# Re-timing the attention-output stores on the SP queue and the drain steps of the software-pipelined front section

A Trainium2 kernel in raw Bass, reviewed for correctness before it was run.

## The reference

~~~python
import numpy as np
import jax
import jax.numpy as jnp
def _softmax(x, axis=-1):
    return jax.nn.softmax(x, axis=axis)
def _gelu(x):
    return jax.nn.gelu(x, approximate=True)
def _silu(x):
    return jax.nn.silu(x)
def _sigmoid(x):
    return jax.nn.sigmoid(x)
def _layernorm(x, axis=-1, eps=1e-05):
    m = jnp.mean(x, axis=axis, keepdims=True)
    v = jnp.var(x, axis=axis, keepdims=True)
    return (x - m) / jnp.sqrt(v + eps)
def _scatter_add(tgt, idx, src, axis=0):
    return tgt.at[idx].add(src)
def _segment_sum(src, seg, n):
    return jax.ops.segment_sum(src, seg, n)
kernel_name = 'mk_adaln_ffn_d2_seqx_r8_19e266'
def setup_inputs(seed: int=0):
    np.random.seed(seed)
    _w = jnp.asarray
    def _rec_inputs():
        import jax
        import jax.numpy as jnp
        _rk = jax.random.key(seed)
        x = 7.22e-05 + 1 * jax.random.normal(jax.random.fold_in(_rk, 1), (16, 128, 128), jnp.float32)
        _lenS = 128 - jax.random.randint(jax.random.fold_in(_rk, 7), (16,), 0, max(1, 128 // 4) + 1, jnp.int32)
        _lenS2 = 128 - jax.random.randint(jax.random.fold_in(_rk, 8), (16,), 0, max(1, 128 // 4) + 1, jnp.int32)
        fside_BxSxS_0 = 4.13588e-05 + 0.999923 * jax.random.normal(jax.random.fold_in(_rk, 11), (16, 128, 128), jnp.float32)
        itok_B_18_1004 = jax.random.randint(jax.random.fold_in(_rk, 12), (16,), 18, 1005, jnp.int32)
        itok_B_0_2 = jax.random.randint(jax.random.fold_in(_rk, 13), (16,), 0, 3, jnp.int32)
        return (x, fside_BxSxS_0, itok_B_18_1004, itok_B_0_2)
    x, fside_BxSxS_0, itok_B_18_1004, itok_B_0_2 = _rec_inputs()
    def _L0_cond_setup():
        import jax, jax.numpy as jnp
        import numpy as np
        B, L1, L2, DIN, DOUT, H = (8, 128, 128, 128, 128, 16)
        DH = DOUT // H
        SCALE = 1.0 / np.sqrt(DH).astype(np.float32)
        key = jax.random.key(seed)
        ks = jax.random.split(key, 13)
        s = 0.02
        return {'seq1': jax.random.normal(ks[0], (B, L1, DIN), jnp.float32), 'seq2': jax.random.normal(ks[1], (B, L2, DIN), jnp.float32), 'seq_len1': jax.random.randint(ks[2], (B,), 1, L1 + 1, jnp.int32), 'Wq': jax.random.normal(ks[3], (DIN, DOUT), jnp.float32) * s, 'bq': jnp.zeros((DOUT,), jnp.float32), 'Wk': jax.random.normal(ks[4], (DIN, DOUT), jnp.float32) * s, 'bk': jnp.zeros((DOUT,), jnp.float32), 'Wv': jax.random.normal(ks[5], (DIN, DOUT), jnp.float32) * s, 'bv': jnp.zeros((DOUT,), jnp.float32), 'Wo': jax.random.normal(ks[6], (DOUT, DOUT), jnp.float32) * s, 'bo': jnp.zeros((DOUT,), jnp.float32), 'b_prev': jax.random.normal(ks[7], (1, 1, DIN), jnp.float32) * s, 'b_self': jax.random.normal(ks[8], (1, 1, DIN), jnp.float32) * s}
    _L0_cond_all = _L0_cond_setup()
    _L0_cond_in = {k: v for k, v in _L0_cond_all.items() if k in ('Wq', 'bq', 'Wk', 'bk', 'Wv', 'bv', 'Wo', 'bo', 'b_prev', 'b_self')}
    del _L0_cond_all
    def _L0_ffn_setup():
        import jax, jax.numpy as jnp
        import numpy as np
        from jax import lax
        D_MODEL = 128
        D_FF = 512
        NUM_EXPERTS = 24
        TOP_K = 2
        key = jax.random.key(seed)
        ks = jax.random.split(key, 7)
        s1 = 1.0 / np.sqrt(D_MODEL)
        s2 = 1.0 / np.sqrt(D_FF)
        x = jax.random.normal(ks[0], (2, 128, D_MODEL), dtype=jnp.float32)
        gate_w = jax.random.uniform(ks[1], (D_MODEL, NUM_EXPERTS), jnp.float32, -s1, s1)
        gate_b = jax.random.uniform(ks[2], (NUM_EXPERTS,), jnp.float32, -s1, s1)
        w1 = jax.random.uniform(ks[3], (NUM_EXPERTS, D_MODEL, D_FF), jnp.float32, -s1, s1)
        b1 = jax.random.uniform(ks[4], (NUM_EXPERTS, D_FF), jnp.float32, -s1, s1)
        w2 = jax.random.uniform(ks[5], (NUM_EXPERTS, D_FF, D_MODEL), jnp.float32, -s2, s2)
        b2 = jax.random.uniform(ks[6], (NUM_EXPERTS, D_MODEL), jnp.float32, -s2, s2)
        return {'x': x, 'gate_w': gate_w, 'gate_b': gate_b, 'w1': w1, 'b1': b1, 'w2': w2, 'b2': b2}
    _L0_ffn_all = _L0_ffn_setup()
    _L0_ffn_in = {k: v for k, v in _L0_ffn_all.items() if k in ('gate_w', 'gate_b', 'w1', 'b1', 'w2', 'b2')}
    del _L0_ffn_all
    def _L1_cond_setup():
        import jax, jax.numpy as jnp
        import numpy as np
        NEG_INF = -1e+30
        key = jax.random.key(seed)
        k1, k2, k3, k4, k5 = jax.random.split(key, 5)
        B, S, D, A = (16, 128, 128, 32)
        hidden = jax.random.normal(k1, (B, S, D), dtype=jnp.float32)
        W1 = jax.random.normal(k2, (D, A), dtype=jnp.float32) / np.sqrt(D)
        b1 = jax.random.normal(k3, (A,), dtype=jnp.float32) * 0.01
        v = jax.random.normal(k4, (A,), dtype=jnp.float32) / np.sqrt(A)
        prompt_type_ids = jax.random.randint(k5, (B,), 0, 3, dtype=jnp.int32)
        return {'hidden': hidden, 'W1': W1, 'b1': b1, 'v': v, 'prompt_type_ids': prompt_type_ids}
    _L1_cond_all = _L1_cond_setup()
    _L1_cond_in = {k: v for k, v in _L1_cond_all.items() if k in ('W1', 'b1', 'v')}
    del _L1_cond_all
    def _L1_ffn_setup():
        import jax, jax.numpy as jnp
        import numpy as np
        B, S, D = (1, 256, 128)
        E, K, F = (8, 2, 176)
        NS = 2
        SCALE = 2.5
        def _swiglu_mlp(x, wg, wu, wd):
            return jax.nn.silu(x @ wg) * (x @ wu) @ wd
        key = jax.random.key(seed)
        ks = jax.random.split(key, 8)
        s = 0.02
        return {'hidden_states': jax.random.normal(ks[0], (B, S, D), jnp.float32), 'gate_w': jax.random.normal(ks[1], (E, D), jnp.float32) * s, 'w_gate': jax.random.normal(ks[2], (E, D, F), jnp.float32) * s, 'w_up': jax.random.normal(ks[3], (E, D, F), jnp.float32) * s, 'w_down': jax.random.normal(ks[4], (E, F, D), jnp.float32) * s, 'sw_gate': jax.random.normal(ks[5], (D, F * NS), jnp.float32) * s, 'sw_up': jax.random.normal(ks[6], (D, F * NS), jnp.float32) * s, 'sw_down': jax.random.normal(ks[7], (F * NS, D), jnp.float32) * s}
    _L1_ffn_all = _L1_ffn_setup()
    _L1_ffn_in = {k: v for k, v in _L1_ffn_all.items() if k in ('gate_w', 'w_gate', 'w_up', 'w_down', 'sw_gate', 'sw_up', 'sw_down')}
    del _L1_ffn_all
    return {'x': x, 'fside_BxSxS_0': fside_BxSxS_0, 'itok_B_18_1004': itok_B_18_1004, 'itok_B_0_2': itok_B_0_2, 'L0_cond_Wq': _L0_cond_in['Wq'], 'L0_cond_bq': _L0_cond_in['bq'], 'L0_cond_Wk': _L0_cond_in['Wk'], 'L0_cond_bk': _L0_cond_in['bk'], 'L0_cond_Wv': _L0_cond_in['Wv'], 'L0_cond_bv': _L0_cond_in['bv'], 'L0_cond_Wo': _L0_cond_in['Wo'], 'L0_cond_bo': _L0_cond_in['bo'], 'L0_cond_b_prev': _L0_cond_in['b_prev'], 'L0_cond_b_self': _L0_cond_in['b_self'], 'L0_ffn_gate_w': _L0_ffn_in['gate_w'], 'L0_ffn_gate_b': _L0_ffn_in['gate_b'], 'L0_ffn_w1': _L0_ffn_in['w1'], 'L0_ffn_b1': _L0_ffn_in['b1'], 'L0_ffn_w2': _L0_ffn_in['w2'], 'L0_ffn_b2': _L0_ffn_in['b2'], 'L1_cond_W1': _L1_cond_in['W1'], 'L1_cond_b1': _L1_cond_in['b1'], 'L1_cond_v': _L1_cond_in['v'], 'L1_ffn_gate_w': _L1_ffn_in['gate_w'], 'L1_ffn_w_gate': _L1_ffn_in['w_gate'], 'L1_ffn_w_up': _L1_ffn_in['w_up'], 'L1_ffn_w_down': _L1_ffn_in['w_down'], 'L1_ffn_sw_gate': _L1_ffn_in['sw_gate'], 'L1_ffn_sw_up': _L1_ffn_in['sw_up'], 'L1_ffn_sw_down': _L1_ffn_in['sw_down']}
def reference(x, fside_BxSxS_0, itok_B_18_1004, itok_B_0_2, L0_cond_Wq, L0_cond_bq, L0_cond_Wk, L0_cond_bk, L0_cond_Wv, L0_cond_bv, L0_cond_Wo, L0_cond_bo, L0_cond_b_prev, L0_cond_b_self, L0_ffn_gate_w, L0_ffn_gate_b, L0_ffn_w1, L0_ffn_b1, L0_ffn_w2, L0_ffn_b2, L1_cond_W1, L1_cond_b1, L1_cond_v, L1_ffn_gate_w, L1_ffn_w_gate, L1_ffn_w_up, L1_ffn_w_down, L1_ffn_sw_gate, L1_ffn_sw_up, L1_ffn_sw_down):
    import jax
    import jax.numpy as jnp
    def _L0_cond_ref(seq1, seq2, seq_len1, Wq, bq, Wk, bk, Wv, bv, Wo, bo, b_prev, b_self):
        import jax, jax.numpy as jnp
        import numpy as np
        B, L1, L2, DIN, DOUT, H = (8, 128, 128, 128, 128, 16)
        DH = DOUT // H
        SCALE = 1.0 / np.sqrt(DH).astype(np.float32)
        b, l1, _ = seq1.shape
        l2 = seq2.shape[1]
        query = seq2 + b_self
        key = jnp.concatenate([seq1 + b_prev, seq2 + b_self], 1)
        value = jnp.concatenate([seq1, seq2], 1)
        q = (query @ Wq + bq).reshape(b, l2, H, DH).transpose(0, 2, 1, 3)
        k = (key @ Wk + bk).reshape(b, l1 + l2, H, DH).transpose(0, 2, 1, 3)
        v = (value @ Wv + bv).reshape(b, l1 + l2, H, DH).transpose(0, 2, 1, 3)
        score_prev = jnp.einsum('bhqd,bhkd->bhqk', q, k[:, :, :l1]) * SCALE
        score_self = (q * k[:, :, l1:]).sum(-1, keepdims=True) * SCALE
        mask = jnp.arange(l1)[None, :] < seq_len1[:, None]
        score_prev = jnp.where(mask[:, None, None, :], score_prev, -jnp.inf)
        score = jnp.concatenate([score_prev, score_self], -1)
        weights = jax.nn.softmax(score, axis=-1)
        attn = jnp.einsum('bhqk,bhkd->bhqd', weights[..., :-1], v[:, :, :l1])
        attn = attn + weights[..., -1:] * v[:, :, l1:]
        attn = attn.transpose(0, 2, 1, 3).reshape(b, l2, H * DH)
        return attn @ Wo + bo
    def _L0_ffn_ref(x, gate_w, gate_b, w1, b1, w2, b2):
        import jax, jax.numpy as jnp
        import numpy as np
        from jax import lax
        D_MODEL = 128
        D_FF = 512
        NUM_EXPERTS = 24
        TOP_K = 2
        gate_scores = jnp.einsum('bsd,de->bse', x, gate_w) + gate_b
        topk_val, topk_idx = lax.top_k(gate_scores, TOP_K)
        sparse_gates = jax.nn.softmax(topk_val, axis=-1)
        combine = jnp.sum(jax.nn.one_hot(topk_idx, NUM_EXPERTS, dtype=x.dtype) * sparse_gates[..., None], axis=-2)
        h = jax.nn.gelu(jnp.einsum('bsd,edf->besf', x, w1) + b1[None, :, None, :], approximate=False)
        y = jnp.einsum('besf,efd->besd', h, w2) + b2[None, :, None, :]
        out = jnp.einsum('bse,besd->bsd', combine, y)
        return out + x
    def _L1_cond_ref(hidden, W1, b1, v, prompt_type_ids):
        import jax, jax.numpy as jnp
        import numpy as np
        NEG_INF = -1e+30
        B, S, D = hidden.shape
        attn_in = jnp.tanh(jnp.einsum('bsd,da->bsa', hidden, W1) + b1)
        scores = jnp.einsum('bsa,a->bs', attn_in, v)
        idx = jnp.arange(S)
        j = idx[:, None]
        l = idx[None, :]
        prefix_m = l <= j
        postfix_m = l >= j
        cloze_m = l != j
        pt = prompt_type_ids[:, None, None]
        mask = jnp.where(pt == 0, prefix_m[None], jnp.where(pt == 1, postfix_m[None], cloze_m[None]))
        masked_scores = jnp.where(mask, scores[:, None, :], NEG_INF)
        p = jax.nn.softmax(masked_scores, axis=-1)
        cnt = jnp.sum(mask, axis=-1).astype(hidden.dtype)
        pooled = jnp.einsum('bjl,bld->bjd', p, hidden) / cnt[..., None]
        return pooled
    def _L1_ffn_ref(hidden_states, gate_w, w_gate, w_up, w_down, sw_gate, sw_up, sw_down):
        import jax, jax.numpy as jnp
        import numpy as np
        B, S, D = (1, 256, 128)
        E, K, F = (8, 2, 176)
        NS = 2
        SCALE = 2.5
        def _swiglu_mlp(x, wg, wu, wd):
            return jax.nn.silu(x @ wg) * (x @ wu) @ wd
        identity = hidden_states
        x = hidden_states.reshape(-1, hidden_states.shape[-1])
        T = x.shape[0]
        logits = x.astype(jnp.float32) @ gate_w.astype(jnp.float32).T
        scores = jax.nn.softmax(logits, axis=-1)
        topk_w, topk_i = jax.lax.top_k(scores, K)
        topk_w = topk_w / (topk_w.sum(-1, keepdims=True) + 1e-20) * SCALE
        combine = jnp.zeros((T, E), jnp.float32).at[jnp.arange(T)[:, None], topk_i].set(topk_w)
        g = jax.nn.silu(jnp.einsum('td,edf->etf', x, w_gate)) * jnp.einsum('td,edf->etf', x, w_up)
        expert_out = jnp.einsum('etf,efd->etd', g, w_down)
        y = jnp.einsum('te,etd->td', combine, expert_out).astype(x.dtype)
        y = y.reshape(identity.shape)
        return y + _swiglu_mlp(identity, sw_gate, sw_up, sw_down)
    x = x + _L0_ffn_ref(_L0_cond_ref(x, fside_BxSxS_0, itok_B_18_1004, L0_cond_Wq, L0_cond_bq, L0_cond_Wk, L0_cond_bk, L0_cond_Wv, L0_cond_bv, L0_cond_Wo, L0_cond_bo, L0_cond_b_prev, L0_cond_b_self), L0_ffn_gate_w, L0_ffn_gate_b, L0_ffn_w1, L0_ffn_b1, L0_ffn_w2, L0_ffn_b2)
    x = x + _L1_ffn_ref(_L1_cond_ref(x, L1_cond_W1, L1_cond_b1, L1_cond_v, itok_B_0_2), L1_ffn_gate_w, L1_ffn_w_gate, L1_ffn_w_up, L1_ffn_w_down, L1_ffn_sw_gate, L1_ffn_sw_up, L1_ffn_sw_down)
    return x
_drawn_inputs = setup_inputs
def setup_inputs(seed=0):
    import zlib
    import numpy as np
    out = dict(_drawn_inputs(seed))
    spreads = {'L0_cond_bq': (0.0, 0.8),
     'L0_cond_bk': (0.0, 2.0),
     'L0_cond_bv': (0.0, 0.1),
     'L0_cond_bo': (0.0, 0.1)}
    factors = {'fside_BxSxS_0': 8.0,
     'L0_cond_Wq': 8.0,
     'L0_cond_Wk': 8.0,
     'L0_cond_Wv': 6.225,
     'L0_cond_b_prev': 8.0,
     'L0_cond_b_self': 8.0,
     'L0_ffn_gate_b': 3.371,
     'L0_ffn_w1': 4.445,
     'L0_ffn_b1': 5.646,
     'L0_ffn_w2': 3.397,
     'L0_ffn_b2': 8.826,
     'L1_cond_W1': 8.0,
     'L1_cond_b1': 200.0,
     'L1_cond_v': 8.0,
     'L1_ffn_gate_w': 8.0,
     'L1_ffn_w_gate': 8.0,
     'L1_ffn_w_up': 8.0,
     'L1_ffn_w_down': 8.0,
     'L1_ffn_sw_gate': 8.0,
     'L1_ffn_sw_up': 8.0,
     'L1_ffn_sw_down': 8.0}
    for name, (base, spread) in spreads.items():
        noise = np.random.default_rng([zlib.crc32(name.encode()), seed]).standard_normal(out[name].shape)
        drawn = base * np.exp(spread * noise) if base else spread * noise
        out[name] = jnp.asarray(drawn.astype(out[name].dtype))
    for name, factor in factors.items():
        out[name] = (out[name] * factor).astype(out[name].dtype)
    return out
~~~

## The kernel before

This version deadlocked:

~~~text
DeadlockException: Deadlock detected!
simulate(): machine quiescent with 11 timeline(s) still parked — deadlock:
  core 0 I-111: parked on SemWait { wait: SyncWait { sync_type: semaphore, id: 144, ant_name: Some("a_ready"), wait_mode: sem_ge_imm, wait_value: Some(3), wait_reg: None }, receive_overhead_ns: 0 }
  core 0 I-1174: parked on SemWait { wait: SyncWait { sync_type: semaphore, id: 151, ant_name: Some("slots_ready"), wait_mode: sem_ge_imm, wait_value: Some(2), wait_reg: None }, receive_overhead_ns: 8 }
  core 0 I-2274: parked on DeviceAcquire { device: Engine { engine: PE, component: WAIT_STAGE }, role: OTHER, parts: DeviceParts { mask: 65535, mode: 0 } }
  core 0 I-2274: parked on SemWait { wait: SyncWait { sync_type: semaphore, id: 109, ant_name: Some("s_in0"), wait_mode: sem_ge_imm, wait_value: Some(128), wait_reg: None }, receive_overhead_ns: 29 }
  core 0 I-2275: parked on DeviceAcquire { device: Engine { engine: PE, component: WAIT_STAGE }, role: OTHER, parts: DeviceParts { mask: 65535, mode: 0 } }
  core 0 I-2277: parked on DeviceAcquire { device: Engine { engine: PE, component: WAIT_STAGE }, role: OTHER, parts: DeviceParts { mask: 65535, mode: 0 } }
  core 0 I-5148: parked on SemWait { wait: SyncWait { sync_type: semaphore, id: 119, ant_name: Some("x_in_ps"), wait_mode: sem_ge_imm, wait_value: Some(7), wait_reg: None }, receive_overhead_ns: 4 }
[cut]
~~~

Parts that the change does not touch are left out, as marked.

~~~python
from contextlib import ExitStack
import concourse.bass as bass
from concourse import mybir
ALU = mybir.AluOpType
ACT = mybir.ActivationFunctionType
AX_X = mybir.AxisListType.X
F32 = mybir.dt.float32
BF16 = mybir.dt.bfloat16
I32 = mybir.dt.int32
U32 = mybir.dt.uint32
P = 128
B = 16
H = 16
DH = P // H
NG, NJ = 4, 4
SCALE = float(DH) ** -0.5
BIG = 1.0e30
E0, F0 = 24, 512
C0 = F0 // P
RUNS = B + 1
REGION = RUNS * P
RING = 4
PAD_TILES = RING - 1
ZERO_TILES = 12
MIN_TILES = B * P * 2 // P
MAX_TILES = B * P * 2 // P + E0 + PAD_TILES + 1
YROWS = MAX_TILES * P
E1, F1 = 8, 176
FS = 2 * F1
FR = F1 - P
NSH = [(0, 128), (128, 128), (256, 96)]
NS1 = len(NSH)
RW = P + 2
TILES1 = B * P * 2 // P + E1
RING1 = 10
FILL_TILES = 14
FILLS = 10
XS_TILES = FILLS * FILL_TILES
YS1 = B * P * 2
A1 = 32
ROUTE_SCALE = 2.5
BLK = 4
NB = B // BLK
W = BLK * P
def attention_moe_kernel(nc, a, out, at_dram, ids_dram, ys_dram, xs1_dram, ys1_dram):
    ctx = ExitStack()
    with ctx:
        def sb(name, shape, dt=F32):
            return ctx.enter_context(nc.sbuf_tensor(name, shape, dt))
        def bank(name):
            return ctx.enter_context(nc.psum_tensor(name, [P, 512], F32))
        def sem(name):
            return ctx.enter_context(nc.semaphore(name))
# ... lines 54 to 129 left out
        aT = [sb(f"aT{i}", [P, P]) for i in range(2)]
        a_all = sb("a_all", [P, B, P])
        lg = sb("lg", [P, E0])
        top8 = sb("top8", [P, 8])
# ... lines 134 to 268 left out
        aT_ready = sem("aT_ready")
        a_ready = sem("a_ready")
        a_stored = sem("a_stored")
        tok_next = sem("tok_next")
        listed = sem("listed")
# ... lines 274 to 293 left out
        table_ready = sem("table_ready")
        table_in_ps = sem("table_in_ps")
        plan_ready = sem("plan_ready")
        gap_exp = sem("gap_exp")
        yslot_ready = sem("yslot_ready")
        biases_in = sem("biases_in")
        w2_in = sem("w2_in")
        tile_in = [sem(f"tile_in{r}") for r in ring]
        xT_in_ps = sem("xT_in_ps")
        xT_ready = sem("xT_ready")
        hid_in_ps = sem("hid_in_ps")
        gelu_done = sem("gelu_done")
        y_in_ps = sem("y_in_ps")
        y_ready = sem("y_ready")
        y_out = [sem(f"y_out{r}") for r in ring]
        gathered = [sem(f"gathered{i}") for i in range(2)]
        xr_in = [sem(f"xr_in{i}") for i in range(2)]
        x2_ready = sem("x2_ready")
        f_pe = sem("f_pe")
        f_act = sem("f_act")
        f_dve = sem("f_dve")
        b_pe = sem("b_pe")
        b_act = sem("b_act")
        b_dve = sem("b_dve")
        gu_in_ps = sem("gu_in_ps")
        silu_done = sem("silu_done")
        hsh_ready = sem("hsh_ready")
        out_acc = sem("out_acc")
        shared_in = sem("shared_in")
        filled = sem("filled")
        ht1_zero = sem("ht1_zero")
        rows_sent = sem("rows_sent")
        plan1_ready = sem("plan1_ready")
        xt1_in = [sem(f"xt1_in{r}") for r in range(RING1)]
        xT1_in_ps = sem("xT1_in_ps")
        xT1_ready = sem("xT1_ready")
        gu1_in_ps = sem("gu1_in_ps")
        silu1_done = sem("silu1_done")
        ht1_ready = sem("ht1_ready")
        hT1_in_ps = sem("hT1_in_ps")
        hT1_ready = sem("hT1_ready")
        y1_in_ps = sem("y1_in_ps")
        yb1_ready = sem("yb1_ready")
        y1_sent = [sem(f"y1_sent{r}") for r in range(RING1)]
        yy_in = [sem(f"yy_in{k}") for k in range(NB)]
        ob_ready = sem("ob_ready")
        ob_out = [sem(f"ob_out{i}") for i in range(2)]
        psT = banks[0:2]
        psA = banks[2:4]
        psY, psZ, psX, psO = banks[4:8]
        ps_ks, ps_k = psY[:, 0:P], psY[:, P:2 * P]
        OW = H * (DH + 1)
        ps_o, ps_self = psY[:, 0:OW], psY[:, OW:OW + H]
        ps_rank, ps_tot = (psY[:, OW + H + E0 * k:OW + H + E0 * (k + 1)] for k in range(2))
        ps_a, ps_lg = psY[:, 208:208 + P], psY[:, 336:336 + E0]
        ps_v, ps_vs, ps_q = (psZ[:, i * P:(i + 1) * P] for i in range(3))
        ps_xf, ps_att, ps_aT = psX[:, 0:256], psX[:, 256:384], psX[:, 384:512]
        FIRST_CONSTS = 8
        CONSTS = 18
        ALL_CONSTS = CONSTS + 20
        CHAIN_TYPES = 13
        STEPS = B + 6
        STORES = B + 3
        FRONT_PE, FRONT_ACT, BACK_PE, BACK_ACT, BACK_DVE = 3, 3, 5, 4, 5
        LEAD = 8
        LOADS = 6
        def pipeline(eng, step):
            for i in range(LEAD):
                step(i, i % 2, i // 2)
            with eng.Fori(LEAD // 2, B // 2) as n:
                for p in range(2):
                    step(2 * n + p, p, n)
            for i in range(B, STEPS):
                step(i, i % 2, i // 2)
        def known(i):
            return type(i) is int
        def active(i, lag):
            return not known(i) or 0 <= i - lag < B
        def upto(v):
            return min(v, B) if known(v) else v
        def atleast(eng, s, v):
            if not known(v) or v > 0:
                eng.wait_ge(s, v)
        def carry(eng):
            eng.sem_inc(carried, 1)
        block = ctx.enter_context(nc.Block())
        @block.sync
        def _(sp):
            def load(i, p, n):
                if known(i) and i >= B:
                    return
                if not known(i) or i >= 2:
                    sp.wait_ge(x_in_ps, i - 1)
                sp.dma_start(xin[p][:, :], a["x"][bass.ds(i, 1)].rearrange("o t d -> (o t) d")).then_inc(s_in[p], 16)
                sp.dma_start(fin[p][:, :], a["fside_BxSxS_0"][bass.ds(i, 1)].rearrange("o t d -> (o t) d")).then_inc(s_in[p], 16)
            load(0, 0, 0)
            for dst, name in ((wq, "Wq"), (wk, "Wk")):
                sp.dma_start(dst[:, :], a[f"L0_cond_{name}"]).then_inc(w_att, 16)
            for n, ap in enumerate((a["L0_cond_b_prev"].rearrange("a b d -> d (a b)"),
                                    a["L0_cond_b_self"].rearrange("a b d -> d (a b)"),
                                    a["L0_cond_bk"].unsqueeze(1), a["L0_cond_bq"].unsqueeze(1))):
                sp.dma_start(cols[:, n:n + 1], ap).then_inc(w_att, 16)
            sp.dma_start(lens_i[:, :], a["itok_B_18_1004"].unsqueeze(0).broadcast_to([P, B])).then_inc(w_att, 16)
            sp.dma_start(wv[:, :], a["L0_cond_Wv"]).then_inc(w_att, 16)
            load(1, 1, 0)
            sp.dma_start(types_i[:, :], a["itok_B_0_2"].unsqueeze(0).broadcast_to([P, B])).then_inc(w_rest, 16)
            sp.dma_start(wo[:, :], a["L0_cond_Wo"]).then_inc(w_rest, 16)
            sp.dma_start(cols[:, 6:7], a["L0_cond_bv"].unsqueeze(1)).then_inc(w_rest, 16)
            sp.dma_start(cols[:, 4:5], a["L0_cond_bo"].unsqueeze(1)).then_inc(w_rest, 16)
            sp.dma_start(cols[0:A1, 5:6], a["L1_cond_b1"].unsqueeze(1)).then_inc(w_rest, 16)
            for dst, ap, n in ((boB, a["L0_cond_bo"], P), (gate0bB, a["L0_ffn_gate_b"], E0)):
                sp.dma_start(dst[:, :], ap.unsqueeze(0).broadcast_to([P, n])).then_inc(w_rest, 16)
            sp.dma_start(gate0[:, :], a["L0_ffn_gate_w"]).then_inc(w_rest, 16)
            sp.wait_ge(pool_const, FIRST_CONSTS)
            for part in range(RUNS * E0 // (P // 2)):
                sp.dma_start(ids_dram[(P // 2) * part:(P // 2) * (part + 1), :], zrow[0:P // 2, :]).then_inc(listed, 16)
            sp.dma_start(ids_dram[(P // 2) * (part + 1):, :], zrow[0:RUNS * E0 % (P // 2), :]).then_inc(listed, 16)
            for i in range(2, LOADS):
                load(i, i % 2, i // 2)
            sp.dma_start(w1c[:, :], a["L1_cond_W1"]).then_inc(w_l1, 16)
            sp.dma_start(vcol[:, :], a["L1_cond_v"].unsqueeze(1)).then_inc(w_l1, 16)
            sp.dma_start(gate1[:, :], a["L1_ffn_gate_w"]).then_inc(w_l1, 16)
            sp.dma_start(wgu1[:, :, 0:F1], a["L1_ffn_w_gate"].rearrange("e d f -> d e f")).then_inc(w_l1, 16)
            sp.dma_start(wgu1[:, :, F1:2 * F1], a["L1_ffn_w_up"].rearrange("e d f -> d e f")).then_inc(w_l1, 16)
            sp.dma_start(wda1[:, :, :], a["L1_ffn_w_down"].rearrange("e f d -> f e d")[0:P]).then_inc(w_l1, 16)
            sp.dma_start(wdb1[:, :, :], a["L1_ffn_w_down"].rearrange("e f d -> f e d")[P:F1]).then_inc(w_l1, 16)
            sp.dma_start(wsg[:, :], a["L1_ffn_sw_gate"]).then_inc(w_l1, 16)
            sp.dma_start(wsu[:, :], a["L1_ffn_sw_up"]).then_inc(w_l1, 16)
            for c, (f, m) in enumerate(NSH):
                sp.dma_start(wsd[0:m, c, :], a["L1_ffn_sw_down"][f:f + m, :]).then_inc(w_l1, 16)
            def store(i):
                sp.wait_ge(a_ready, i - 2)
                sp.dma_start(at_dram[bass.ds(i - 3, 1)].rearrange("o t d -> (o t) d"),
                             a_all[:, bass.ds(i - 3, 1), :].rearrange("p o d -> p (o d)")).then_inc(a_stored, 16)
            def keep_w2(e):
                for k in range(2):
                    sp.dma_start(w2_all[:, bass.ds(e + k, 1), :].rearrange("p o f -> p (o f)"),
                                 a["L0_ffn_w2"][bass.ds(e + k, 1)].rearrange("o p f -> (o p) f")).then_inc(w2_in, 16)
            for i in range(3, LOADS):
                store(i)
                if i >= 4:
                    keep_w2(2 * (i - 4))
            sp.dma_start(b2_all, a["L0_ffn_b2"].unsqueeze(0).broadcast_to([P, E0, P])).then_inc(biases_in, 16)
            sp.wait_ge(pool_const, ALL_CONSTS)
            xs1_t = xs1_dram.rearrange("(g m p) d -> g p m d", p=P, m=FILL_TILES)
            with sp.Fori(LOADS // 2, B // 2) as n:
                for p in range(2):
                    load(2 * n + p, p, n)
                    store(2 * n + p)
                    keep_w2(4 * n + (2 * p - 8))
                    sp.dma_start(xs1_t[bass.ds(2 * n + (p - LOADS), 1)].rearrange("o p m d -> (o p) m d"),
                                 fill[:, :].unsqueeze(1).broadcast_to([P, FILL_TILES, RW])).then_inc(filled, 16)
            ys_t = ys_dram.rearrange("(j p) d -> p j d", p=P)
            for i in range(B, STORES):
                store(i)
                for j in range((i - B) * ZERO_TILES, MAX_TILES, (STORES - B) * ZERO_TILES):
                    sp.dma_start(ys_t[:, j:j + ZERO_TILES, :], zrow[:, :].unsqueeze(1).broadcast_to([P, ZERO_TILES, P])).then_inc(zeroed, 16)
            sp.wait_ge(plan_ready, 1)
            nl = sp.value_load(rounds[0:1, 0:1], min_val=MIN_TILES // RING - 1, max_val=MAX_TILES // RING - 1)
            w1_d = a["L0_ffn_w1"]
            def load_tile(j, r, wait):
                if wait is not None:
                    sp.wait_ge(gelu_done, C0 * wait)
                e = sp.value_load(table_i[0:1, bass.ds(j, 1)], min_val=0, max_val=E0 - 1)
                sp.dma_start(w1[r][:, :], w1_d[bass.ds(e, 1)].rearrange("o d f -> (o d) f")).then_inc(tile_in[r], 16)
            for r in ring:
                load_tile(r, r, None)
            with sp.Fori(1, nl + 1) as n:
                for r in ring:
                    load_tile(RING * n + r, r, RING * n + (r - RING + 1))
            for k in range(NB):
                if k >= 2:
                    sp.wait_ge(x2_ready, k - 1)
                sp.dma_start(xr[k % 2][:, :, :], a["x"][BLK * k:BLK * (k + 1)].rearrange("b t d -> t b d")).then_inc(xr_in[k % 2], 16)
            sp.wait_ge(plan1_ready, 1)
            sp.wait_ge(filled, 16 * FILLS)
            sp.wait_ge(rows_sent, 16 * 2 * B)
            xs1_j = xs1_dram.rearrange("(m p) d -> m p d", p=P)
            for j in range(TILES1):
                r, n = j % RING1, j // RING1
                if n > 0:
                    sp.wait_ge(y1_sent[r], 16 * n)
                m = sp.value_load(place1[0:1, j:j + 1], min_val=0, max_val=XS_TILES - 1)
                sp.dma_start(xt1[r][:, :], xs1_j[bass.ds(m, 1)].rearrange("o p d -> (o p) d")).then_inc(xt1_in[r], 16)
            for r in range(RING1):
                sp.wait_ge(y1_sent[r], 16 * (TILES1 // RING1))
            ys1_t = ys1_dram.rearrange("(b t k) d -> t b k d", t=P, k=2)
            for k in range(NB):
                sp.dma_start(yy[k], ys1_t[:, BLK * k:BLK * (k + 1), :, :]).then_inc(yy_in[k], 16)
            for k in range(NB):
                sp.wait_ge(ob_ready, k + 1)
                sp.dma_start(out[BLK * k:BLK * (k + 1)].rearrange("b t d -> t b d"), ob[k % 2][:, :, :]).then_inc(ob_out[k % 2], 16)
            for p in range(2):
                sp.wait_ge(ob_out[p], 16 * (NB // 2))
        @block.gpsimd
        def _(pool):
            g = nc.gpsimd
            def select(t, op, pattern, base, mult, fill):
                return g.affine_select(out=t, in_=t, compare_op=op, fill=fill, base=base, pattern=pattern,
                                       channel_multiplier=mult)
            steps = [0]
            def done(ins):
                steps[0] += 1
                ins.then_inc(pool_const, 1)
                pool.wait_ge(pool_const, steps[0])
            done(g.memset(ident[:, :], 0.0))
            done(select(ident[:, :], ALU.not_equal, [[-1, P]], 0, 1, 1.0))
            done(g.memset(ind[:, :], SCALE))
            done(select(ind[:, :], ALU.is_ge, [[-DH, H]], 0, 1, 0.0))
            done(select(ind[:, :], ALU.is_ge, [[DH, H]], DH - 1, -1, 0.0))
            done(g.iota(iota_p[:, :], pattern=[[0, 1]], base=0, channel_multiplier=1, allow_small_or_imprecise_dtypes=True))
            done(g.iota(iota_k[:, :], pattern=[[1, P]], base=0, channel_multiplier=0, allow_small_or_imprecise_dtypes=True))
            done(g.memset(zrow[:, :], 0.0))
            assert steps[0] == FIRST_CONSTS
            done(g.tensor_copy(identb[:, :], ident[:, :]))
            done(g.memset(onesb[:, :], 1.0))
            done(g.memset(before[:, :], 1.0))
            done(select(before[:, :], ALU.is_gt, [[1, P]], 0, -1, 0.0))
# ... lines 512 to 571 left out
            def gather_tile(j, r, wait):
                if wait is not None:
                    pool.wait_ge(xT_in_ps, wait)
                g.tensor_copy(row_r[r][:, :], tile_rows[:, bass.ds(j, 1)]).then_inc(copied, 1)
                pool.wait_ge(copied, j + 1)
                carry(pool)
                g.indirect_dma_start(xt[r][:, :], None, at_dram.rearrange("b t d -> (b t) d"),
                                     bass.IndirectOffsetOnAxis(ap=row_r[r][:, 0:1], axis=0)).then_inc(xt_in[r], 16)
            pool.wait_ge(rows_ready, 1)
            pool.wait_ge(a_stored, 16 * B)
            for r in ring:
                gather_tile(r, r, None)
            nl = pool.value_load(rounds[0:1, 0:1], min_val=MIN_TILES // RING - 1, max_val=MAX_TILES // RING - 1)
            with pool.Fori(1, nl + 1) as n:
                for r in ring:
# ... lines 587 to 623 left out
        def _(pe):
# ... lines 625 to 629 left out
            def scores(i, p, j):
# ... lines 631 to 636 left out
                if j % 2 == 0:
                    atleast(pe, sub_done, 2 * b + j // 2)
                else:
                    atleast(pe, exp_done, 4 * b + (j - 1))
                pe.matmul(psA[j % 2][:, :], qexp[p][:, j, :], kexp[p].rearrange("p g k -> p (g k)"), start=True, stop=True).then_inc(a_in_ps, 1)
            def turned_weights(i, g, lag):
                if not active(i, lag):
                    return
                b = i - lag
                pe.wait_ge(exp_done, 4 * b + (g + 1))
                atleast(pe, pT_ready, 4 * b + (g - 1))
                for j in range(NJ):
                    m = pe.transpose(psT[g % 2][:, j * P:(j + 1) * P], ps[g % 2][:, j, :], ident[:, :])
                m.then_inc(pT_in_ps, 1)
            def weighted_values(i, q, g, lag):
                if not active(i, lag):
                    return
                b = i - lag
                pe.wait_ge(pT_ready, 4 * b + (g + 1))
                if g == 0:
                    pe.wait_ge(v_ready, b + 1)
                    atleast(pe, oT_ready, b)
                for t in range(NG):
                    m = pe.matmul(psO[32 * t:32 * (t + 1), g * P:(g + 1) * P], v32[q][:, NJ * t + g, :],
                                  pT[g % 2][:, t * P:(t + 1) * P], start=True, stop=True)
                m.then_inc(pv_done, 1)
            def step(i, p, n):
                scores(i, p, 0)
                turned_weights(i, 3, 3)
                weighted_values(i, 1 - p, 2, 3)
                if active(i, 4):
                    pe.wait_ge(att_ready, i - 3)
                    if active(i, 1):
                        pe.wait_ge(x_read, i)
                    atleast(pe, aT_ready, i - 4)
                    pe.transpose(ps_att, att[p][:, :], ident[:, :]).then_inc(att_in_ps, 1)
                if active(i, 1):
                    pe.wait_ge(x_read, i)
                    atleast(pe, v_ready, i - 1)
                    pe.matmul(ps_v, xfT[1 - p][:, 0:P], wv[:, :], start=True, stop=True)
                    pe.matmul(ps_vs, xfT[1 - p][:, P:2 * P], wv[:, :], start=True, stop=True).then_inc(z_in_ps, 1)
                scores(i, p, 1)
                turned_weights(i, 0, 2)
                weighted_values(i, 1 - p, 3, 3)
                if active(i, 1):
                    if known(i) and i == 1:
                        pe.wait_ge(cb_ready, 1)
                    atleast(pe, a_ready, i - 4)
                    atleast(pe, mid_read, i - 1)
                    pe.matmul(ps_q, wq[:, :], xfT[1 - p][:, P:2 * P], start=True, stop=True)
                    pe.matmul(ps_k, wk[:, :], xfT[1 - p][:, 0:P], start=True, stop=True)
                    pe.matmul(ps_ks, wk[:, :], xfT[1 - p][:, P:2 * P], start=True, stop=True).then_inc(kqv_in_ps, 1)
                if active(i, 4):
                    if known(i) and i == 4:
                        pe.wait_ge(w_rest, 16 * 8)
                    pe.wait_ge(attT_ready, i - 3)
                    pe.matmul(ps_aT, wo[:, :], attT[p][:, :], start=True, stop=True).then_inc(aT_in_ps, 1)
                scores(i, p, 2)
                turned_weights(i, 1, 2)
                weighted_values(i, p, 0, 2)
                if active(i, 1):
                    pe.wait_ge(prod_ready, i)
                else:
                    atleast(pe, a_ready, i - 4)
                m = None
                if active(i, 3):
                    pe.wait_ge(oT_ready, i - 2)
                    o = ps_o.rearrange("p (t g c) -> p g t c", t=NG, g=NJ)
                    for g in range(NJ):
                        m = pe.matmul(o[:, g, :, :], oT[:, g * P:(g + 1) * P],
                                      ident[:, :].rearrange("p (t c) -> p t c", t=NG)[:, :, 0:DH + 1], start=True, stop=True)
                if active(i, 5):
                    if known(i) and i == 5:
                        pe.wait_ge(pool_const, CONSTS)
                    pe.wait_ge(picks_ready, i - 4)
                    pe.matmul(ps_rank, before[:, :], picked[1 - p][:, :], start=True, stop=True)
                    m = pe.matmul(ps_tot, onesb[:, :], picked[1 - p][:, :], start=True, stop=True)
                if active(i, 1):
                    m = pe.matmul(ps_self, prod[:, :], ind[:, :], start=True, stop=True)
                if m is not None:
                    m.then_inc(mid_in_ps, 1)
                scores(i, p, 3)
                turned_weights(i, 2, 2)
                weighted_values(i, p, 1, 2)
                if active(i, 0):
                    atleast(pe, aT_ready, i - 3)
                    pe.wait_ge(s_in[p], 32 * (n + 1))
                    pe.transpose(ps_xf[:, 0:P], xin[p][:, :], ident[:, :])
                    pe.transpose(ps_xf[:, P:2 * P], fin[p][:, :], ident[:, :]).then_inc(x_in_ps, 1)
                if active(i, 4):
                    pe.wait_ge(mid_read, i)
                    pe.wait_ge(aT_ready, i - 3)
                    pe.matmul(ps_a, attT[p][:, :], wo[:, :], start=True, stop=True)
                    pe.matmul(ps_lg, aT[p][:, :], gate0[:, :], start=True, stop=True).then_inc(y_in_ps, 1)
            pipeline(pe, step)
            pe.wait_ge(table_ready, 1)
            pe.wait_ge(mid_read, B + 4)
            pe.wait_ge(a_ready, B)
            pe.transpose(psY[0:1, 0:P], table[:, 0:1], ident[:, :]).then_inc(table_in_ps, 1)
            pe.wait_ge(aT_ready, B)
            pe.wait_ge(rows_in, 16)
            pe.transpose(psX[:, 0:P], tile_ids[:, :], ident[:, :]).then_inc(rows_in_ps, 1)
            pe.wait_ge(v_ready, B)
            pe.wait_ge(w_l1, 16 * 12)
            pe.transpose(psZ[:, 0:E1], gate1[:, :], ident[0:E1, 0:E1]).then_inc(gT_in_ps, 1)
            pe.wait_ge(plan_ready, 1)
            nl = pe.value_load(rounds[0:1, 0:1], min_val=MIN_TILES // RING - 1, max_val=MAX_TILES // RING - 1)
            def transpose_tile(j, r, n):
                pe.wait_ge(xt_in[r], 16 * (n + 1))
                pe.transpose(banks[4 + r % 2][:, 0:P], xt[r][:, :], ident[:, :]).then_inc(xT_in_ps, 1)
            def up(j, r, n, first):
                pe.wait_ge(tile_in[r], 16 * (n + 1))
                pe.wait_ge(xT_ready, j + 1)
                for c in range(C0):
                    if not first or r > 0:
                        pe.wait_ge(gelu_done, C0 * (j - 1) + (c + 1))
                    pe.matmul(banks[c][:, 0:P], w1[r][:, c * P:(c + 1) * P], xT[r % 2][:, :], start=True, stop=True).then_inc(hid_in_ps, 1)
            def down(j, r):
                e = pe.value_load(table_i[0:1, bass.ds(j, 1)], min_val=0, max_val=E0 - 1)
                for c in range(C0):
                    pe.wait_ge(gelu_done, C0 * j + (c + 1))
                    m = pe.matmul(banks[6 + r % 2][:, 0:P], hT[r % 2][:, c, :],
                                  w2_all[:, bass.ds(e, 1), c * P:(c + 1) * P].rearrange("p o d -> p (o d)"), start=(c == 0), stop=(c == C0 - 1))
                m.then_inc(t_in_ps, 1)
            def round_of_tiles(n, first):
# ... lines 762 to 829 left out
            def shared(k, c):
                n = NS1 * k + c
                f, m = NSH[c]
                up, down = (banks[2], banks[3]) if c != 1 else (pc[k % 2], pd[k % 2])
                if c == 1:
                    if k + 2 < NB:
                        pe.wait_ge(f_dve, k + 3)
                elif n > 0:
                    pe.wait_ge(hsh_ready, n - 1 if c == 2 else n)
                pe.matmul(up[0:m, :], wsg[:, f:f + m], plT[k % 2], start=True, stop=True)
                pe.matmul(down[0:m, :], wsu[:, f:f + m], plT[k % 2], start=True, stop=True).then_inc(gu_in_ps, 1)
# ... lines 841 to 872 left out
            def up1(j):
                e = expert(j)
                pe.wait_ge(xT1_ready, j + 1)
                if j >= 2:
                    pe.wait_ge(ht1_ready, j - 1)
                pe.matmul(banks[2 + j % 2][:, 0:2 * F1], xT1[j % 2][:, :], wgu1[:, bass.ds(e, 1), :].rearrange("p o f -> p (o f)"),
                          start=True, stop=True).then_inc(gu1_in_ps, 1)
            def turn_hidden1(j):
# ... lines 881 to 886 left out
            def down1(j):
# ... lines 888 to 891 left out
                y = banks[6 + j % 2][:, 0:P]
                pe.matmul(y, hT1[j % 2][:, 0:P], wda1[:, bass.ds(e, 1), :].rearrange("p o d -> p (o d)"), start=True, stop=False)
                pe.matmul(y, hT1[j % 2][0:FR, P:2 * P], wdb1[:, bass.ds(e, 1), :].rearrange("p o d -> p (o d)"), start=False, stop=True).then_inc(y1_in_ps, 1)
            pe.wait_ge(plan1_ready, 1)
            pe.wait_ge(shared_in, NB)
# ... lines 897 to 907 left out
        def _(act):
            s = nc.scalar
            def weights(i, g, lag):
# ... lines 911 to 913 left out
                if g % 2 == 0:
                    act.wait_ge(sub_done, 2 * b + (g // 2 + 1))
                    s.activation(ps[0][:, :, :], ps[0][:, :, :], ACT.Exp).then_inc(exp_done, 1)
                else:
                    act.wait_ge(top_ready, 2 * b + (g // 2 + 1))
                    atleast(act, pT_in_ps, 4 * b + (g - 1))
# ... lines 920 to 930 left out
            def step(i, p, n):
# ... lines 932 to 969 left out
                if active(i, 1):
# ... lines 971 to 973 left out
                    atleast(act, pv_done, 4 * (i - 2))
                    km = keymask[:, bass.ds(i - 1, 1)]
                    s.activation(v32[1 - p][:, :, 0:DH], ps_v.rearrange("p (h d) -> p h d", h=H), ACT.Identity, scale=km)
                    s.activation(v32[1 - p][:, :, DH:DH + 1], ones_h[:, :, :], ACT.Identity, scale=km).then_inc(v_ready, 1)
# ... lines 978 to 982 left out
            act.wait_ge(plan_ready, 1)
            nl = act.value_load(rounds[0:1, 0:1], min_val=MIN_TILES // RING - 1, max_val=MAX_TILES // RING - 1)
            ys_t = ys_dram.rearrange("(j p) d -> j p d", p=P)
            act.wait_ge(zeroed, 16 * (MAX_TILES // ZERO_TILES))
            def send(j, r):
                act.wait_ge(y_ready, j + 1)
                act.dma_start(ys_t[bass.ds(j, 1)].rearrange("o p d -> (o p) d"), yb[r][:, :]).then_inc(y_out[r], 16)
            def round_of_tiles(n, first):
                for r in ring:
# ... lines 992 to 1032 left out
            def shared(k, c):
                n, m = NS1 * k + c, NSH[c][1]
                act.wait_ge(gu_in_ps, n + 1)
                if n >= 2:
                    act.wait_ge(hsh_ready, n - 1)
                s.activation(sg[n % 2][0:m, :], (banks[2] if c != 1 else pc[k % 2])[0:m, :], ACT.Silu).then_inc(silu_done, 1)
            for n in range(NB + 2):
                for stage in range(3):
# ... lines 1041 to 1059 left out
        def _(dve):
# ... lines 1061 to 1113 left out
            def below_maximum(i, p, g):
# ... lines 1115 to 1125 left out
                if g % 2 == 1:
                    v.tensor_tensor(*least).then_inc(top_ready, 1)
                else:
                    cm.link(v.tensor_tensor(*least))
                    atleast(dve, pT_in_ps, 4 * b + (g - 1))
                    v.tensor_tensor(ps[0][:, :, :], view, ofg(ntop).unsqueeze(2).broadcast_to([P, NG, P]), ALU.add).then_inc(sub_done, 1)
            def slot_stages(i, p):
                if not active(i, 6):
                    return
                b = i - 6
                sl = slotf[:, bass.ds(b, 1), :].rearrange("p o k -> p (o k)")
                cr.start(b)
                cr.k = 2
                cr.join()
                cr.link(v.tensor_tensor(rank[:, :], rank[:, :], region_of[:, :], ALU.add))
                cr.link(v.tensor_tensor(rsel[:, :, :], onehot[:, bass.ds(b, 1), :, :].rearrange("p o k e -> p (o k) e"),
                                        rank[:, :].unsqueeze(1).broadcast_to([P, 2, E0]), ALU.mult))
                cr.link(v.tensor_reduce(sl, rsel[:, :, :], AX_X, ALU.add))
# ... lines 1144 to 1146 left out
            def pick_stages(i, p):
# ... lines 1148 to 1155 left out
                cl.link(v.tensor_copy(topf[:, :], topi[:, 0:2]))
                oh = onehot[:, bass.ds(b, 1), :, :].rearrange("p o k e -> p (o k) e")
                cl.add(v.tensor_tensor(oh, iota_e[:, :].unsqueeze(1).broadcast_to([P, 2, E0]),
                                       topf[:, :].unsqueeze(2).broadcast_to([P, 2, E0]), ALU.is_equal))
                cl.link(v.tensor_tensor(gap[:, bass.ds(b, 1)], top8[:, 1:2], top8[:, 0:1], ALU.subtract))
                v.tensor_tensor(picked[1 - p][:, :], onehot[:, bass.ds(b, 1), 0, :].rearrange("p o e -> p (o e)"),
                                onehot[:, bass.ds(b, 1), 1, :].rearrange("p o e -> p (o e)"), ALU.add).then_inc(picks_ready, 1)
            def step(i, p, n):
                hd = lambda t: t[:, :].rearrange("p (h d) -> p h d", h=H)
# ... lines 1165 to 1167 left out
                if active(i, 5):
                    cl.start(i - 5)
                    dve.wait_ge(y_in_ps, i - 4)
                    cl.add(v.tensor_tensor(lg[:, :], ps_lg, gate0bB[:, :], ALU.add))
                    v.tensor_tensor(a_all[:, bass.ds(i - 5, 1), :].rearrange("p o d -> p (o d)"), ps_a, boB[:, :], ALU.add).then_inc(a_ready, 1)
                below_maximum(i, p, 0)
                slot_stages(i, p)
# ... lines 1175 to 1180 left out
                if active(i, 1):
# ... lines 1182 to 1185 left out
                    v.scalar_tensor_tensor(out=kA[:, :], in0=ps_k, scalar=ps_k[:, 0:1],
                                           in1=valid[:, bass.ds(i - 1, 1), :].rearrange("p o k -> p (o k)"),
                                           op0=ALU.subtract, op1=ALU.mult).then_inc(kA_ready, 1)
                    cq.join()
# ... lines 1190 to 1206 left out
                if active(i, 1):
                    v.tensor_scalar(nself[1 - p][:, :], ps_self, -1.0, None, ALU.mult).then_inc(mid_read, 1)
                elif i <= B + 4 and i >= 1:
                    v.tensor_copy(y_token[:, :], ps_self[:, 0:1]).then_inc(mid_read, 1)
                if active(i, 3):
# ... lines 1212 to 1216 left out
                if active(i, 2):
                    cm.link(v.scalar_tensor_tensor(out=mm[:, :], in0=mx[:, :], scalar=nolen[:, bass.ds(i - 2, 1)], in1=nself[p][:, :],
                                                   op0=ALU.add, op1=ALU.min))
                    atleast(dve, ws_ready, i - 2)
# ... lines 1221 to 1262 left out
            v.engine_nop().then_inc(gT_ready, 1)
            nl = dve.value_load(rounds[0:1, 0:1], min_val=MIN_TILES // RING - 1, max_val=MAX_TILES // RING - 1)
            def take_xT(j, r, first):
                dve.wait_ge(xT_in_ps, j + 1)
# ... lines 1267 to 1269 left out
            def take_y(j, r, n):
                e = dve.value_load(table_i[0:1, bass.ds(j, 1)], min_val=0, max_val=E0 - 1)
                dve.wait_ge(t_in_ps, j + 1)
                atleast(dve, y_out[r], 16 * n)
                v.tensor_tensor(yb[r][:, :], banks[6 + r % 2][:, 0:P], b2_all[:, bass.ds(e, 1), :].rearrange("p o d -> p (o d)"),
                                ALU.add).then_inc(y_ready, 1)
            def round_of_tiles(n):
                first = known(n) and n == 0
                for r in ring:
                    j = RING * n + r
                    take_xT(j + 1, (r + 1) % RING, first)
                    if r > 0 or not first:
                        take_y(j - 1, (r - 1) % RING, n - 1 if r == 0 else n)
            dve.wait_ge(biases_in, 16)
            take_xT(0, 0, True)
# ... lines 1285 to 1301 left out
            def mixing(k):
# ... lines 1303 to 1314 left out
                cx.join()
                dve.wait_ge(a_ready, B)
                v.tensor_tensor(x2[:, blk, :], mix2[:, :, :], a_all[:, blk, :], ALU.add).then_inc(x2_ready, 1)
            def cond(k, stage):
                bp, ba = BACK_PE * k, BACK_ACT * k
# ... lines 1320 to 1370 left out
            def shared(k, c):
                n, m = NS1 * k + c, NSH[c][1]
                dve.wait_ge(silu_done, n + 1)
                if k > 0:
                    dve.wait_ge(out_acc, k)
                v.tensor_tensor(hsh[c][0:m, :], sg[n % 2][0:m, :], (banks[3] if c != 1 else pd[k % 2])[0:m, :], ALU.mult).then_inc(hsh_ready, 1)
            def shared_sum(k):
                blk = slice(BLK * k, BLK * (k + 1))
# ... lines 1379 to 1450 left out
_INS = ['x', 'fside_BxSxS_0', 'itok_B_18_1004', 'itok_B_0_2', 'L0_cond_Wq', 'L0_cond_bq', 'L0_cond_Wk', 'L0_cond_bk', 'L0_cond_Wv',
# ... lines 1452 to 1454 left out
def kernel(**inputs):
# ... lines 1456 to 1465 left out
    for name in _INS:
        v = _np.ascontiguousarray(laid[name])
        arrays[f"in_{name}_dram"] = v
        aps[name] = nc.dram_tensor(f"in_{name}_dram", v.shape, _mybir.dt.from_np(v.dtype), kind="ExternalInput").ap()
    out = nc.dram_tensor("out_0_dram", (B, P, P), F32, kind="ExternalOutput").ap()
    at = nc.dram_tensor("attention_output", (B, P, P), F32, kind="Internal").ap()
    ids = nc.dram_tensor("expert_tokens", (E0 * RUNS, P), F32, kind="Internal").ap()
    ys = nc.dram_tensor("expert_outputs", (YROWS, P), F32, kind="Internal").ap()
    xs1 = nc.dram_tensor("layer1_rows", (XS_TILES * P, RW), F32, kind="Internal").ap()
    ys1 = nc.dram_tensor("layer1_outputs", (YS1, P), F32, kind="Internal").ap()
# ... lines 1476 to 1479 left out
~~~

## The change

The front pipeline produces the attention output of sample b at step b + 5, so the SP queue now stores sample i - 6 at its step i. Six stores after the load loop finish the job. The early part of the SP program only prefetches inputs and expert weights and no longer waits for attention outputs. On the tensor engine, the wait that protects the shared psY bank in the drain now covers only the steps that still write that bank.

~~~diff
--- before.py
+++ after.py
@@ -352,9 +352,9 @@
         CONSTS = 18
         ALL_CONSTS = CONSTS + 20
         CHAIN_TYPES = 13
         STEPS = B + 6
-        STORES = B + 3
+        STORES = B + 6
         FRONT_PE, FRONT_ACT, BACK_PE, BACK_ACT, BACK_DVE = 3, 3, 5, 4, 5
         LEAD = 8
         LOADS = 6
         def pipeline(eng, step):
@@ -421,19 +421,17 @@
             sp.dma_start(wsu[:, :], a["L1_ffn_sw_up"]).then_inc(w_l1, 16)
             for c, (f, m) in enumerate(NSH):
                 sp.dma_start(wsd[0:m, c, :], a["L1_ffn_sw_down"][f:f + m, :]).then_inc(w_l1, 16)
             def store(i):
-                sp.wait_ge(a_ready, i - 2)
-                sp.dma_start(at_dram[bass.ds(i - 3, 1)].rearrange("o t d -> (o t) d"),
-                             a_all[:, bass.ds(i - 3, 1), :].rearrange("p o d -> p (o d)")).then_inc(a_stored, 16)
+                sp.wait_ge(a_ready, i - 5)
+                sp.dma_start(at_dram[bass.ds(i - 6, 1)].rearrange("o t d -> (o t) d"),
+                             a_all[:, bass.ds(i - 6, 1), :].rearrange("p o d -> p (o d)")).then_inc(a_stored, 16)
             def keep_w2(e):
                 for k in range(2):
                     sp.dma_start(w2_all[:, bass.ds(e + k, 1), :].rearrange("p o f -> p (o f)"),
                                  a["L0_ffn_w2"][bass.ds(e + k, 1)].rearrange("o p f -> (o p) f")).then_inc(w2_in, 16)
-            for i in range(3, LOADS):
-                store(i)
-                if i >= 4:
-                    keep_w2(2 * (i - 4))
+            for i in range(4, LOADS):
+                keep_w2(2 * (i - 4))
             sp.dma_start(b2_all, a["L0_ffn_b2"].unsqueeze(0).broadcast_to([P, E0, P])).then_inc(biases_in, 16)
             sp.wait_ge(pool_const, ALL_CONSTS)
             xs1_t = xs1_dram.rearrange("(g m p) d -> g p m d", p=P, m=FILL_TILES)
             with sp.Fori(LOADS // 2, B // 2) as n:
@@ -445,9 +443,9 @@
                                  fill[:, :].unsqueeze(1).broadcast_to([P, FILL_TILES, RW])).then_inc(filled, 16)
             ys_t = ys_dram.rearrange("(j p) d -> p j d", p=P)
             for i in range(B, STORES):
                 store(i)
-                for j in range((i - B) * ZERO_TILES, MAX_TILES, (STORES - B) * ZERO_TILES):
+                for j in range((i - B) * ZERO_TILES, MAX_TILES, 3 * ZERO_TILES) if i < B + 3 else ():
                     sp.dma_start(ys_t[:, j:j + ZERO_TILES, :], zrow[:, :].unsqueeze(1).broadcast_to([P, ZERO_TILES, P])).then_inc(zeroed, 16)
             sp.wait_ge(plan_ready, 1)
             nl = sp.value_load(rounds[0:1, 0:1], min_val=MIN_TILES // RING - 1, max_val=MAX_TILES // RING - 1)
             w1_d = a["L0_ffn_w1"]
@@ -695,9 +693,9 @@
                 turned_weights(i, 1, 2)
                 weighted_values(i, p, 0, 2)
                 if active(i, 1):
                     pe.wait_ge(prod_ready, i)
-                else:
+                elif i <= B + 4:
                     atleast(pe, a_ready, i - 4)
                 m = None
                 if active(i, 3):
                     pe.wait_ge(oT_ready, i - 2)
~~~

## The check

The check is the build for the chip, then a run in the instruction-level simulator with its race detector on. The run must end, and the outputs must be finite and agree with the reference within bounds. The ways it can end:

A. it passes
B. a data race: two accesses to the same memory (SBUF, PSUM or DRAM) that nothing orders, a PSUM bank conflict among them
C. a semaphore race: a wait that different increments can meet, or an increment or clear that is not ordered with a wait and can change what the wait sees
D. deadlock or hang: instructions wait on each other for ever, whether the build finds the cycle, the simulator stops, or the run times out
E. NaN or inf turns up in an output or on the way
F. wrong values: finite, but they differ from the reference by more than the check allows
G. a read of memory that was never written or still holds another tile's data, or an access out of bounds
H. the build refuses the kernel: no space, an operand or instruction that the hardware rules do not allow, or a check of the builder such as low-precision accumulation
I. the chip stops the program with an error

## The review, before the run

**The old stop.** SP stood at `a_ready >= 3` in `store(5)`, before it had issued `load(6)`. The vector engine writes sample 2 in step 7. PE stood in step 6 at `s_in0 >= 128`, which is `load(6)`. That is a closed cycle.

**SP against the pipeline, new timing.** In the Fori, trip i (6 to 15) issues `load(i)` and then waits `a_ready >= i - 5`.
- That value comes in vector step i - 1, which needs `y_in_ps >= i - 5` from PE step i - 2. Loads up to i are already issued, so the wait needs no later load.
- `load(7)` sits behind a_ready 1 (vector step 5). `load(15)` sits behind a_ready 9 (vector step 13). No cycle.
- `load(i)` waits `x_in_ps >= i - 1`, so the slot's previous sample has been transposed. Safe.
- `pool_const >= ALL_CONSTS` still precedes `load(6)`. The old trace shows a `slots_ready >= 2` wait, presumably Pool's and past its constants. Those lines are hidden.

**Counts.**
- Stores: the loop covers samples 0 to 9 and `range(B, STORES)` covers 10 to 15. That gives 16 stores against Pool's `a_stored, 16 * B`. The last wait is a_ready 16, the final value.
- Each store reads `a_all` sample i - 6 after a_ready i - 5, so the write is ordered before the read. The index runs 0 to 15, in bounds.
- `keep_w2`: pairs 0 and 2 come early, then 2i - 8 for i = 6 to 15 gives 4 to 22. All 24 experts load once.
- Fills: ten trips against `16 * FILLS`.
- Zeroing: i = 16 gives 0 and 36, i = 17 gives 12 and 48, i = 18 gives 24. That is five DMAs, equal to `MAX_TILES // ZERO_TILES` = 5. The conditional expression in the `for` is valid Python.
- Waits on DMA semaphores touched here use full totals, as the Trainium skill's DMA page requires.

**PE drain.** Steps run 0 to 21. The old `else` would ask for a_ready 17 at step 21, which never comes. `elif i <= B + 4` stops at step 20 with a_ready 16.
- Vector step 20 supplies that from y_in_ps 16, issued at the end of PE step 19.
- Step 21 has no active lag 1, 3, 4 or 5, so `m` is None and PE writes nothing to psY.
- In the Fori, `active(i, 1)` is true, so the comparison never meets a symbolic i.
- `mid_in_ps` increments at steps 1 to 20. `mid_read` increments at 1 to 16 and, through `y_token`, at 17 to 20. The total of 20 meets `pe.wait_ge(mid_read, B + 4)`.

**psY bank.** The Trainium skill's PSUM page says a matmul write beside another engine's read in the same bank and quadrant collides, even at different columns. At steps 17 to 20 the a_ready wait closes the read of `ps_a`. The previous step's `mid_read` wait closes the read of `ps_self` and the ranks. After the pipeline, PE waits `mid_read` and a_ready B before reusing psY.

**Parity.** `att[p]`, `attT[p]` and `aT[p]` at lag 4, `picked[1 - p]` at lag 5 and `v32[1 - p]` at lags 1 and 3 agree. The old run exercised these through PE's mid-stage of step 6.

**Early prefetch.** `b2_all` and the early pairs of `w2_all` now load without waiting for attention outputs. If `b2_all` shared space with a front buffer this could race, but nothing shown suggests it.

**psZ.** `ps_q` shares a bank with `ps_v`, which ScalarE reads. The ordering between them is not visible here. It is unchanged and already ran for several steps.

**Numerics and shapes.** The arithmetic is untouched.

**Least trust.** The drain, steps 16 to 21, on ScalarE and VectorE. Part of it is hidden, and the deadlocked run never reached it. Another wait that outruns its increments could sit there.

A 63%, B 10%, C 3%, D 13%, E 1%, F 5%, G 3%, H 1%, I 1%.

Forecast: A

## The result

The version passed the check. It also gave the right result on a Trainium2 chip.

## Why

**The old cycle.** The stop message fixes both ends.

On SP, `store(5)` stands in code before the loop that issues `load(6)`. It was parked at `a_ready` 3. On PE, step 6 waits for its inputs (`s_in0` 128, which is 32 × 4) before the `ps_a` and `ps_lg` matmuls at the end of that step. Those matmuls give the third `y_in_ps`. The vector engine needs it in step 7 to write sample 2 and raise `a_ready` to 3. So SP waited for a sample that needed the load SP had not yet issued.

**The new timing.** `sp.wait_ge(a_ready, i - 5)` asks for sample i - 6, written in vector step i - 1 from the matmuls of PE step i - 2. The next load behind that wait is `load(i + 1)`, and loads up to i are already issued. The old form asked for sample i - 3. For i = 5 to 14 its matmuls stand in PE step i + 1, behind the very load the wait held back.

Removing `store` from the early loop belongs to the same move. With the new index, `store(3)` would have named sample -3.

**Store order and count.** The wait and the index move together, so the wait still covers the write of the stored sample. A wait of `i - 6` with the same index would leave the read of `a_all` unordered with its write (not run).

Loop trips i = 6 to 15 store samples 0 to 9, and i = 16 to 21 store 10 to 15. Sixteen stores give 256, which `pool.wait_ge(a_stored, 16 * B)` needs. With `STORES = B + 3` kept, only 13 stores would come, 208 in all, and Pool would wait for ever (not run).

**Zeroing.** The new `for` still issues five DMAs: two at i = 16, two at 17 and one at 18. Scalar waits for 16 × 60 // 12 = 80, and five times 16 is 80. The old stride formula with six steps would also have given five, the last at i = 20, so the conditional keeps the zeroing early and does not mend a count.

**PE drain.** The printed code raises `a_ready` once per sample, 16 times. The old `else` asks for i - 4, which is 17 at step 21. `elif i <= B + 4` ends at step 20 with 16, reached in vector step 20 from the `y_in_ps` of PE step 19.

Step 21 leaves `m` as `None`, since lags 1, 3 and 5 are all past the last sample, and lag 4 is past too. So the dropped wait guarded no write of `psY`. Had the bound been `B`, the `a_ready` wait would also be gone at step 18, and no printed line shows another wait that keeps the `ps_o` matmuls there off the vector engine's read of `ps_a` in that bank (not run). A symbolic `i` never reaches the comparison, because `active(i, 1)` is true inside the Fori.

`mid_in_ps` rises in steps 1 to 20. `mid_read` rises in 1 to 16 and, through `y_token`, in 17 to 20. That total of 20 is what `pe.wait_ge(mid_read, B + 4)` needs.

**Input slots.** `load(i)` waits `x_in_ps >= i - 1`, so the slot's previous sample is already transposed. PE waits for the full 32 per load before that transpose, so with both waits two loads never share a partial count on `s_in[p]`.

**Not settled.** No run shows the new stores with the old `else`, so that second stop rests on counting. The runs also do not show whether a shift of one or two steps would have been enough. The order of the rank reads against `mid_read`, and the storage behind `b2_all`, rest on lines left out and on the clean pass.

## On a chip

A simulator pass orders the accesses it models, but leaves open when the separate DMA engines really finish. The Trainium skill's page "DMA: Bandwidth & Descriptors" says only the full count of a completion semaphore means the data has landed, and the waits on `s_in`, `a_stored` and `zeroed` use full totals. Here the chip run also gave the right result, which shows that run and not every timing.

## The review in hindsight

The forecast was right. The deciding step was the general count: "That value comes in vector step i - 1, which needs `y_in_ps >= i - 5` from PE step i - 2. Loads up to i are already issued". It covers every trip where a check of one trip would not, and it shows the old cycle as the same sum with other numbers. The second deciding step was the drain: 17 would never come, and `elif i <= B + 4` stops at 16 while step 21 writes nothing to `psY`.

One statement went further than its lines. "The previous step's `mid_read` wait closes the read of `ps_self` and the ranks" is shown for `ps_self`, because the increment sits on the instruction that reads it. The read of `ps_rank` is in lines left out, so that half should have been marked as open. The clean race-detector run supports it. Naming the drain as the least trusted place was reasonable, since the stopped run had not reached it.

## What to carry to other kernels

When a queue both loads inputs for a pipeline and stores its results, write for each store the step that produces its value and the last load that step needs, and check that this load stands earlier in the queue. When a store's lag changes, recount everything tied to it: the index, the wait, the first and last trip, and the total another engine waits for. After mending a deadlock, compare each later wait in the drain with the largest value its semaphore can reach, because the stopped run has not tested those steps.
